# A change to a kernel

A Trainium2 kernel in raw Bass. Each change is traced through the code before it is run; then its result is given, and at the end why.

## The inputs

The reference program's inputs, by name, type and shape:

~~~text
L0_attn_inp: float32 [4, 2048, 512]
L0_attn_W_in: float32 [512, 2048]
L0_attn_conv_w: float32 [4, 1, 1024]
L0_attn_conv_b: float32 [1024]
L0_attn_W_x: float32 [1024, 32]
L0_attn_W_dt: float32 [1024, 1024]
L0_attn_b_dt: float32 [1024]
L0_attn_W_out: float32 [1024, 512]
L0_attn_A: float32 [1024, 16]
L0_attn_D: float32 [1024]
L0_ffn_W_r: float32 [512, 512]
L0_ffn_W_k: float32 [512, 512]
L0_ffn_W_v: float32 [512, 512]
L0_ffn_mu_r: float32 [512]
L0_ffn_mu_k: float32 [512]
~~~

## The kernel

This version passes the check below. Parts that the changes do not touch are left out, as marked.

~~~python
from contextlib import ExitStack
import concourse.bass as bass
from concourse import mybir
F32 = mybir.dt.float32
F32R = mybir.dt.float32r
ALU = mybir.AluOpType
ACT = mybir.ActivationFunctionType
P = 128
BATCH, SEQ, DM = 4, 2048, 512
DI, DS, KC = 1024, 16, 4
EPS = 1e-5
NB = DM // P
ND = DI // P
PAD_L, PAD_R = 1, 2
FT = 512
FJ = FT // P
FC = SEQ // FT
NX = FC
T = 256
TJ = T // P
TH = T + PAD_L + PAD_R
MC = SEQ // T
SG = 4
NG = DS // SG
NU = NG * ND
NH = 4
NM = 2
NL = 4
ROW = SEQ + PAD_L + PAD_R
TAIL = T + TH
def ffn_phase(nc, name, x_in, w_r, w_k, w_v, mu_r, mu_k, out, hT_pad=None):
    mixer = hT_pad is not None
    x_v = x_in.rearrange("b (c j p) d -> (b c) p j d", c=FC, p=P)
    out_v = out.rearrange("b (c j p) d -> (b c) p j d", c=FC, p=P)
    with ExitStack() as ctx:
        def sb(n, shape, dt=F32):
            return ctx.enter_context(nc.sbuf_tensor(f"{name}_{n}", shape, dt))
        def sem(n):
            return ctx.enter_context(nc.semaphore(f"{name}_{n}"))
# ... lines 40 to 42 left out
        mu = sb("mu", [P, 2, NB])
        half = sb("half", [P, FJ])
        x = sb("x", [P, NX, FJ, DM])
        stats = sb("stats", [P, FJ, 6])
# ... lines 47 to 66 left out
        ps_kr = [ctx.enter_context(nc.psum_tensor(f"{name}_ps_kr{n}", [P, 512], F32)) for n in range(2)]
        ps_v = [ctx.enter_context(nc.psum_tensor(f"{name}_ps_v{n}", [P, 512], F32)) for n in range(2)]
        ps_t = [ctx.enter_context(nc.psum_tensor(f"{name}_ps_t{n}", [P, 512], F32)) for n in range(2)]
# ... lines 70 to 104 left out
        def over_chunks(eng, prologue, body):
            if prologue:
                prologue()
            with eng.Fori(0, BATCH - 1) as b:
                for c in range(FC):
                    body(b, c, FC * b + c, 0)
            for c in range(FC):
                body(BATCH - 1, c, FC * (BATCH - 1) + c, FC - c)
        def norms_before_2(i, left):
            return 2 * i + 3 - {1: 2, 2: 1}.get(left, 0)
        @block.sync
        def _(sp):
# ... lines 117 to 131 left out
            def body(b, c, i, left):
                sp.wait_ge(s_xs if mixer else s_x1, i + 1)
                sp.dma_start(out_v[i], x[:, c]).then_inc(s_out, 16)
                if left == 0:
                    sp.wait_ge(s_out, 16 * (i + 1))
                    sp.dma_start(x[:, c], x_v[i + NX]).then_inc(s_x[c], 16)
                if mixer:
                    sp.wait_ge(s_t2c, NB * (i + 1))
                    sp.dma_start(hT_pad[:, :, bass.ds(ROW * b + PAD_L + c * FT, FT)], h2T[:, :, 0:FT]).then_inc(s_ht, 16)
# ... lines 141 to 145 left out
        def _(pool):
            nc.gpsimd.memset(ident[:, :], 0.0).then_inc(s_id, 1)
            nc.gpsimd.memset(half[:, :], -0.5).then_inc(s_id, 1)
            pool.wait_ge(s_id, 2)
            nc.gpsimd.affine_select(out=ident[:, :], in_=ident[:, :], compare_op=ALU.not_equal, fill=1.0,
# ... lines 151 to 153 left out
            def power(which, k):
                pool.wait_ge(s_ve, k + 1)
                nc.gpsimd.tensor_tensor(rstd[:, which], ve[:, which], half[:, :], ALU.pow).then_inc(s_rs, 1)
            def shift(i, slot):
                pool.wait_ge(s_tc, NB * (i + 1))
                pool.wait_ge(s_prev, i + 1)
                if not (isinstance(i, int) and i == 0):
                    pool.wait_ge(s_xr, i)
                nc.gpsimd.tensor_tensor(dsh[:, :, :], xhT[:, slot, :, 1:FT + 1], xhT[:, slot, :, 0:FT],
                                        ALU.subtract).then_inc(s_dsh, 1)
            def prologue():
                power(0, 0)
                shift(0, 0)
                power(0, 1)
                shift(1, 1)
                power(0, 2)
            def body(b, c, i, left):
                if left == 0 or left > 2:
                    shift(i + 2, c % 2)
                if mixer:
                    power(1, norms_before_2(i, left))
                    pool.wait_ge(s_h2, FJ * (i + 1))
                    nc.gpsimd.tensor_tensor(x[:, c], x[:, c], h2[:, :, :], ALU.add).then_inc(s_xs, 1)
                if left == 0 or left > 3:
                    power(0, norms_before_2(i, left) + 1 if mixer else i + 3)
            over_chunks(pool, prologue, body)
        @block.scalar
        def _(act):
            def copy_weights():
                for g in range(3 * NB):
                    act.wait_ge(s_wt, g + 1)
                    nc.scalar.activation(w_hi[:, g // NB, g % NB, :], ps_t[g % 2][:, :], ACT.Copy).then_inc(s_wh, 1)
            def copy_xhT(i, slot, seq_start):
                if not (isinstance(i, int) and i < 2):
                    act.wait_ge(s_xr, i - 1)
                if seq_start:
                    nc.scalar.activation(xhT[:, slot, :, 0], ident[:, 0:NB], ACT.Copy, scale=0.0).then_inc(s_prev, 1)
                else:
                    act.wait_ge(s_tc, NB * i)
                    nc.scalar.activation(xhT[:, slot, :, 0], xhT[:, 1 - slot, :, FT], ACT.Copy).then_inc(s_prev, 1)
                for f in range(NB):
                    act.wait_ge(s_t, NB * i + f + 1)
                    nc.scalar.activation(xhT[:, slot, f, 1:FT + 1], ps_t[f % 2][:, :], ACT.Copy).then_inc(s_tc, 1)
            def high_xk(i):
                if not (isinstance(i, int) and i == 0):
                    act.wait_ge(s_kr, 2 * NB * i - NB)
                act.wait_ge(s_mk, NB * (i + 1))
                nc.scalar.activation(xk_hi[:, :, :], mix[:, :, :], ACT.Copy).then_inc(s_hi, 1)
            def high_xr(i):
                if not (isinstance(i, int) and i == 0):
                    act.wait_ge(s_kr, 2 * NB * i)
                act.wait_ge(s_mr, NB * (i + 1))
                nc.scalar.activation(xr_hi[:, :, :], mix[:, :, :], ACT.Copy).then_inc(s_hi, 1)
            def copy_k(i):
                for d in range(NB):
                    act.wait_ge(s_kr, 2 * NB * i + d + 1)
                    nc.scalar.activation(ka[:, d, :], ps_kr[d % 2][:, :], ACT.Relu).then_inc(s_kre, 1)
                    act.wait_ge(s_kre, 2 * NB * i + d + 1)
                    nc.scalar.activation(ka[:, d, :], ka[:, d, :], ACT.Square).then_inc(s_sq, 1)
                    act.wait_ge(s_sq, NB * i + d + 1)
                    nc.scalar.activation(ka_hi[:, d, :], ka[:, d, :], ACT.Copy).then_inc(s_relu, 1)
            def copy_r(i):
                if not (isinstance(i, int) and i == 0):
                    act.wait_ge(s_x1, i)
                for j in range(FJ):
                    act.wait_ge(s_kr, 2 * NB * i + NB + j + 1)
                    nc.scalar.activation(rt[:, j, :], ps_kr[j % 2][:, :], ACT.Tanh, scale=0.5).then_inc(s_kre, 1)
            def prologue():
                act.wait_ge(s_id, 3)
                copy_weights()
                copy_xhT(0, 0, True)
                high_xk(0)
                high_xr(0)
                copy_k(0)
                copy_xhT(1, 1, False)
                high_xk(1)
                copy_r(0)
                high_xr(1)
            def body(b, c, i, left):
                if left == 0 or left > 2:
                    copy_xhT(i + 2, c % 2, c + 2 == FC)
                if left == 0 or left > 1:
                    copy_k(i + 1)
                if mixer:
                    act.wait_ge(s_ht, (2 * BATCH + 1) * 16 + 16 * i)
                    for f in range(NB):
                        act.wait_ge(s_t2, NB * i + f + 1)
                        nc.scalar.activation(h2T[:, f, 0:FT], ps_t[f % 2][:, :], ACT.Copy).then_inc(s_t2c, 1)
                if left == 0 or left > 2:
                    high_xk(i + 2)
                if left == 0 or left > 1:
                    copy_r(i + 1)
                if left == 0 or left > 2:
                    high_xr(i + 2)
            over_chunks(act, prologue, body)
        @block.vector
        def _(dve):
            V = nc.vector
            def norm(which, src, dst, k, done, before):
                st = 2 * FJ * k
                for j in range(FJ):
# ... lines 255 to 266 left out
            def norm1(i, slot, k, nth):
                dve.wait_ge(s_x[slot], 16 * nth)
                def free():
                    if not (isinstance(i, int) and i == 0):
                        dve.wait_ge(s_t, NB * i)
                norm(0, x[:, slot], hx, k, s_hx, free)
# ... lines 273 to 283 left out
            def mixed_k(i, slot):
                mixed(i, slot, 1, xk_lo, xk_hi, s_mk, s_xk)
            def mixed_r(i, slot):
                mixed(i, slot, 0, xr_lo, xr_hi, s_mr, s_xr)
            def split_k(i):
                for d in range(NB):
                    dve.wait_ge(s_relu, NB * i + d + 1)
                    V.tensor_tensor(ka_lo[:, d, :], ka[:, d, :], ka_hi[:, d, :].bitcast(F32),
                                    ALU.subtract).then_inc(s_ka, 1)
# ... lines 293 to 305 left out
            def body(b, c, i, left):
                for j in range(FJ):
                    dve.wait_ge(s_v, FJ * i + j + 1)
                    dve.wait_ge(s_kre, 2 * NB * i + NB + j + 1)
                    V.scalar_tensor_tensor(out=rt[:, j, :], in0=rt[:, j, :], scalar=1.0, in1=ps_v[j % 2][:, :],
                                           op0=ALU.add, op1=ALU.mult).then_inc(s_vt, 1)
                dve.wait_ge(s_vt, FJ * (i + 1))
                for j in range(FJ):
                    ins = V.scalar_tensor_tensor(out=x[:, c, j, :], in0=rt[:, j, :], scalar=0.25,
                                                 in1=x[:, c, j, :], op0=ALU.mult, op1=ALU.add)
                ins.then_inc(s_x1, 1)
                if mixer:
                    dve.wait_ge(s_x1, i + 1)
                    def free():
                        if left in (1, 2):
                            dve.wait_ge(s_t2, NB * i)
                            dve.wait_ge(s_xs, i)
                    norm(1, x[:, c], h2, norms_before_2(i, left), s_h2, free)
                if left == 0 or left > 1:
                    split_k(i + 1)
                if left == 0 or left > 2:
                    mixed_k(i + 2, c % 2)
                if left == 0 or left > 3:
                    nth = (b if c + 3 < FC else b + 1) + 1
                    norm1(i + 3, (c + 3) % NX, norms_before_2(i, left) + 1 if mixer else i + 3, nth)
                if left == 0 or left > 2:
                    mixed_r(i + 2, c % 2)
            over_chunks(dve, None, body)
        @block.tensor
        def _(pe):
            M = nc.tensor
            def turn_weights():
                for g in range(3 * NB):
                    if g >= 2:
                        pe.wait_ge(s_wc, g - 1)
                    for o in range(NB):
                        ins = M.transpose(ps_t[g % 2][:, o * P:(o + 1) * P],
                                          w_nat[g // NB][:, o, (g % NB) * P:(g % NB + 1) * P], ident[:, :])
                    ins.then_inc(s_wt, 1)
            def turn(i, src, ready, done, copied_before):
                pe.wait_ge(ready, FJ * (i + 1))
                for f in range(NB):
                    copied_before(f)
                    for j in range(FJ):
                        ins = M.transpose(ps_t[f % 2][:, j * P:(j + 1) * P], src[:, j, f * P:(f + 1) * P], ident[:, :])
                    ins.then_inc(done, 1)
            def turn1(i):
                def bank(f):
                    if f >= 2:
                        pe.wait_ge(s_tc, NB * i + f - 1)
                    elif mixer and not (isinstance(i, int) and i < 3):
                        pe.wait_ge(s_t2c, NB * (i - 2))
                    elif isinstance(i, int) and i == 0:
                        pe.wait_ge(s_wc, 3 * NB)
                    else:
                        pe.wait_ge(s_tc, NB * i)
                turn(i, hx, s_hx, s_t, bank)
            def turn2(i):
                def bank(f):
                    if f >= 2:
                        pe.wait_ge(s_t2c, NB * i + f - 1)
                    elif isinstance(i, int) and i >= BATCH * FC - 2:
                        pe.wait_ge(s_tc, NB * BATCH * FC)
                        if i == BATCH * FC - 1:
                            pe.wait_ge(s_t2c, NB * i)
                    else:
                        pe.wait_ge(s_tc, NB * (i + 3))
                turn(i, h2, s_h2, s_t2, bank)
            def bank_free(n, first):
                if not (first and n < 2):
                    pe.wait_ge(s_kre, n - 1)
            def split_product(ps, terms):
                last = len(terms) - 1
                for n, (a_hi, a_lo, b_hi, b_lo) in enumerate(terms):
                    M.matmul(ps, a_hi, b_lo, start=(n == 0), stop=False)
                    M.matmul(ps, a_hi, b_hi, start=False, stop=False)
                    ins = M.matmul(ps, a_lo, b_hi, start=False, stop=(n == last))
                return ins
            def k_products(i):
                pe.wait_ge(s_xk, i + 1)
                for d in range(NB):
                    bank_free(2 * NB * i + d, isinstance(i, int) and i == 0 and d < 2)
                    o = slice(d * P, (d + 1) * P)
                    ins = split_product(ps_kr[d % 2][:, :], [
                        (w_hi[:, 1, f, o], w_lo[:, 1, f, o], xk_hi[:, f, :], xk_lo[:, f, :]) for f in range(NB)])
                    ins.then_inc(s_kr, 1)
            def r_products(i):
                pe.wait_ge(s_xr, i + 1)
                for j in range(FJ):
                    bank_free(2 * NB * i + NB + j, False)
                    t = slice(j * P, (j + 1) * P)
                    ins = split_product(ps_kr[j % 2][:, :], [
                        (xr_hi[:, f, t], xr_lo[:, f, t], w_hi[:, 0, f, :], w_lo[:, 0, f, :]) for f in range(NB)])
                    ins.then_inc(s_kr, 1)
            def v_products(i, c):
                pe.wait_ge(s_ka, NB * (i + 1))
                for j in range(FJ):
                    if j >= 2 or not (c == 0):
                        pe.wait_ge(s_vt, FJ * i + (j - 1 if j >= 2 else 0))
                    t = slice(j * P, (j + 1) * P)
                    ins = split_product(ps_v[j % 2][:, :], [
                        (ka_hi[:, d, t], ka_lo[:, d, t], w_hi[:, 2, d, :], w_lo[:, 2, d, :]) for d in range(NB)])
                    ins.then_inc(s_v, 1)
            def prologue():
                pe.wait_ge(s_id, 3)
                pe.wait_ge(s_w, 5 * 16)
                turn_weights()
                turn1(0)
                k_products(0)
                turn1(1)
                r_products(0)
            def body(b, c, i, left):
                if left == 0 or left > 2:
                    turn1(i + 2)
                v_products(i, c)
                if left == 0 or left > 1:
                    k_products(i + 1)
                if mixer:
                    turn2(i)
                if left == 0 or left > 1:
                    r_products(i + 1)
            over_chunks(pe, prologue, body)
def bcast(ap, n):
    return ap.unsqueeze(1).to_broadcast([ap.shape[0], n, ap.shape[1]])
def mixer_phase(nc, hT_pad, xs_in, w_in, conv_w, conv_b, w_x, w_dt, b_dt, w_out, a_mat, d_vec, bc_dram, out):
    xs_v = xs_in.rearrange("b (c j p) d -> (b c) p j d", c=MC, p=P)
    out_v = out.rearrange("b (c j p) d -> (b c) p j d", c=MC, p=P)
    LAST = BATCH * MC - 1
    with ExitStack() as ctx:
        def sb(n, shape):
            return ctx.enter_context(nc.sbuf_tensor(f"mx_{n}", shape, F32))
        def sem(n):
            return ctx.enter_context(nc.semaphore(f"mx_{n}"))
# ... lines 439 to 445 left out
        bdt = sb("bdt", [P, ND])
        a_sb = sb("a", [P, ND, DS])
        d_sb = sb("d", [P, ND])
        hst = sb("hst", [P, ND, DS])
# ... lines 450 to 452 left out
        en = sb("en", [P, 2, T])
        dl = sb("dl", [P, NL, T])
        du = sb("du", [P, 2, T])
        zs = sb("zs", [P, 2, T])
        gy = sb("gy", [P, 2, T])
        bs = sb("bs", [P, NG, SG, T])
        cs = sb("cs", [P, NG, SG, T])
        bc = sb("bc", [2 * DS, T])
        dbu = sb("dbu", [P, NM, SG, T])
        hp = sb("hp", [P, NH, SG, T])
        xo = sb("xo", [P, TJ, DM])
        ps_y = [ctx.enter_context(nc.psum_tensor(f"mx_ps_y{n}", [P, 512], F32)) for n in range(2)]
        ps_da = [ctx.enter_context(nc.psum_tensor(f"mx_ps_da{n}", [P, 2, T], F32)) for n in range(2)]
        ps_o = [ctx.enter_context(nc.psum_tensor(f"mx_ps_o{n}", [P, DM], F32)) for n in range(TJ)]
        ps_m = [ctx.enter_context(nc.psum_tensor(f"mx_ps_m{n}", [P, 512], F32)) for n in range(2)]
        s_id = sem("ident_made")
        s_w = sem("weights_loaded")
        s_mean = sem("w_in_mean")
        s_cen = sem("w_in_centred")
        s_prep = sem("weights_scaled")
        s_ht = [sem(f"hT_loaded{n}") for n in range(2)]
# ... lines 474 to 481 left out
        s_ct = sem("conv_tanh")
        s_u = sem("u_ready")
        s_bc = sem("bc_copied")
        s_bcd = sem("bc_stored")
# ... lines 486 to 491 left out
        s_dl = sem("delta_ready")
        s_du = sem("du_ready")
        s_m1 = sem("dbu_ready")
        s_da = sem("da_ready")
        s_sc = sem("scanned")
        s_m2 = sem("hc_ready")
        s_pr = sem("pairs_added")
# ... lines 499 to 505 left out
        s_o = sem("out_ready")
        s_out = sem("out_stored")
        s_rst = sem("state_zeroed")
        block = ctx.enter_context(nc.Block())
        mean_w = hp[:, 0, 0, 0:P]
        AT = {
            "in": [n - NU for n in (2, 4, 6, 8, 11, 14, 17, 20)],
            "bc": [24 - NU],
            "dt": [NG * b - 2 * NG - 1 for b in range(ND)],
            "gate": [NG * b + 1 for b in range(ND)],
        }
        AT["dt0"] = [n - 1 for n in AT["dt"]]
        DT_EARLY = 4
        YG_AT = [NG * b + NG + 3 for b in range(ND)]
        OUT_AT = [n + 1 for n in YG_AT]
        EVAC_AT = [OUT_AT[-1] + 1]
        TAP, TANH, SILU = 1, 2, 2
        GATE, COPY = 1, 1
        RELU, EXP = 1, 1
        LOG_AT = [AT["dt"][b] + 2 for b in range(1, ND, 2)]
        PAIR_LAG, SUM_LAG = 2, 3
        PAIRED = [n % NG != 0 for n in range(NU)]
        def due(units, n, i, lag=0):
            shifts = (1, 0) if is0(i) else (1, 0, -1)
            return [(b, s) for s in shifts for b, at in enumerate(units) if at + lag == n - NU * s]
        def is0(i):
            return isinstance(i, int) and i == 0
        order = []
        for n in range(NU):
            for kind, units in (("bc", "bc"), ("gate", "gate"), ("in", "in"), ("dt", "dt0")):
                order += [(kind, b, s) for b, s in due(AT[units], n, 0)]
        first_order = [(kind, b) for kind, units in (("in", "in"), ("bc", "bc"), ("dt", "dt0"))
                       for b, at in enumerate(AT[units]) if at < 0]
        def shift(kind, b):
            return 1 if AT[kind][b] < 0 else 0
        def bank(kind, b, c, cp):
            s = shift(kind, b)
            if is0(c) and s:
                return ps_m[first_order.index((kind, b)) % 2]
            return ps_m[(len(first_order) + len(order) * ((cp - s) % 2) + order.index((kind, b, s))) % 2]
        def over_chunks(eng, prologue, body, sequence=None, epilogue=None):
            if prologue:
                prologue()
            if sequence:
                sequence(0)
            body(0, 0)
            body(1, 1)
            with eng.Fori(1, MC // 2) as c2:
                for par in range(2):
                    body(2 * c2 + par, par)
            with eng.Fori(1, BATCH) as b:
                if sequence:
                    sequence(b)
                with eng.Fori(0, MC // 2) as c2:
                    for par in range(2):
                        body(MC * b + 2 * c2 + par, par)
            if epilogue:
                epilogue()
        @block.sync
        def _(sp):
# ... lines 566 to 577 left out
            def load_hT(b, c, par):
                sp.dma_start(hT[:, par], hT_pad[:, :, bass.ds(ROW * b + T * c, TH)]).then_inc(s_ht[par], 16)
            def spread(g, dst, done, first):
                rows = bc_dram[first + SG * g:first + SG * (g + 1), :].rearrange("s t -> (s t)")
                sp.dma_start(dst[:, g].rearrange("p s t -> p (s t)"),
                             rows.unsqueeze(0).to_broadcast([P, SG * T])).then_inc(done[g], 16)
            def store_bc(i):
                sp.wait_ge(s_bc, 16 * (i + 1))
                sp.dma_start(bc_dram[:, :], bc[:, :]).then_inc(s_bcd, 16)
                sp.wait_ge(s_bcd, 16 * (i + 1))
            def chunk(i, par, b_next, c_next):
# ... lines 589 to 592 left out
                for g in range(NG):
                    sp.wait_ge(s_m1, NU * i + NU - NG + g + 1)
                    spread(g, bs, s_bl, 0)
                    sp.wait_ge(s_m2, NU * i + NU - NG + g + 1)
                    spread(g, cs, s_cl, DS)
                    if g == 0:
# ... lines 599 to 608 left out
            def last_pair(b):
                for par in range(2):
                    chunk(MC * b + MC - 2 + par, par, b + 1, par)
# ... lines 612 to 617 left out
            with sp.Fori(1, BATCH) as b:
# ... lines 619 to 621 left out
                last_pair(b)
            sp.wait_ge(s_out, 16 * (LAST + 1))
        @block.gpsimd
        def _(pool):
            G = nc.gpsimd
# ... lines 627 to 631 left out
            def pairs(c, n):
                if PAIRED[n]:
                    k = n % NH
                    pool.wait_ge(s_m2, NU * c + n + 1)
                    G.tensor_tensor(hp[:, k, 0:2, :], hp[:, k, 0:2, :], hp[:, k, 2:4, :], ALU.add).then_inc(s_pr, 1)
            def body(i, par):
                for n in range(NU):
                    b, g = divmod(n, NG)
                    if g == 0:
                        pool.wait_ge(s_dl, ND * i + b + 1)
                        G.tensor_tensor(du[:, b % 2, :], dl[:, b % NL, :], u[:, par, b, :], ALU.mult).then_inc(s_du, 1)
                    if b == 0:
                        pool.wait_ge(s_bl[g], 16 * (i + 1))
                    if g == 0:
                        pool.wait_ge(s_du, ND * i + b + 1)
                    if not (is0(i) and n < NM):
                        pool.wait_ge(s_sc, 2 * NU * i + 2 * (n - NM + 1))
                    G.tensor_tensor(dbu[:, n % NM], bs[:, g], bcast(du[:, b % 2, :], SG), ALU.mult).then_inc(s_m1, 1)
                    if n >= PAIR_LAG:
                        pairs(i, n - PAIR_LAG)
                    elif not is0(i):
                        pairs(i - 1, NU + n - PAIR_LAG)
            over_chunks(pool, None, body, None, lambda: [pairs(LAST, n) for n in range(NU - PAIR_LAG, NU)])
        @block.scalar
        def _(act):
            A = nc.scalar
            def tap0(c, cp, b):
                act.wait_ge(s_pi, ND * c + b + 1)
                A.activation(u[:, cp, b, :], bank("in", b, c, cp)[:, 0:T], ACT.Identity, scale=cw[:, 0, b:b + 1],
                             bias=cb[:, b:b + 1]).then_inc(s_c0, 1)
            def conv_tanh(c, cp, b):
                act.wait_ge(s_cq, ND * c + b + 1)
                A.activation(ct[:, b % 2, :], u[:, cp, b, :], ACT.Tanh).then_inc(s_ct, 1)
            def copy_bc(c, cp):
                act.wait_ge(s_pb, c + 1)
                if not is0(c):
                    act.wait_ge(s_bcd, 16 * c)
                A.activation(bc[:, :], bank("bc", 0, c, cp)[0:2 * DS, 0:T], ACT.Copy).then_inc(s_bc, 16)
            def relu(c, cp, b):
                ps = bank("dt", b, c, cp)[:, 0:T]
                act.wait_ge(s_pd, ND * c + b + 1)
                A.activation(en[:, b % 2, :], ps, ACT.Abs, bias=bdt[:, b:b + 1]).then_inc(s_abs, 1)
                A.activation(dl[:, b % NL, :], ps, ACT.Relu, bias=bdt[:, b:b + 1]).then_inc(s_rl, 1)
            def exp_neg(c, b):
                act.wait_ge(s_abs, ND * c + b + 1)
                A.activation(en[:, b % 2, :], en[:, b % 2, :], ACT.Exp, scale=-1.0).then_inc(s_en, 1)
            def log(c, pair):
                act.wait_ge(s_en, ND * c + 2 * pair + 2)
                A.activation(en[:, :, :], en[:, :, :], ACT.Ln, bias=1.0).then_inc(s_sp, 1)
            def gate_tanh(c, cp, b):
                act.wait_ge(s_pz, ND * c + b + 1)
                if b >= 2 or not is0(c):
                    act.wait_ge(s_g, ND * c + b - 1)
                A.activation(zs[:, b % 2, :], bank("gate", b, c, cp)[:, 0:T], ACT.Tanh, scale=0.5).then_inc(s_zt, 1)
            def prologue():
                act.wait_ge(s_w, 16 * 9)
                act.wait_ge(s_prep, 3)
                for b in range(ND):
                    tap0(0, 0, b)
                    conv_tanh(0, 0, b)
                copy_bc(0, 0)
                A.preload_act_table_set("natural_log_exp_and_others")
                for b in range(2):
                    relu(0, 0, b)
                    exp_neg(0, b)
                log(0, 0)
                A.preload_act_table_set("exp_and_others")
            def body(i, par):
                for n in range(NU):
                    b, g = divmod(n, NG)
                    if g == 0:
                        act.wait_ge(s_dl, ND * i + b + 1)
                    for half in range(2):
                        if not (is0(i) and n == 0):
                            act.wait_ge(s_sc, 2 * NU * i + 2 * n - 1 + half + (1 if n == 0 and half == 0 else 0))
                        for k in range(2):
                            s = SG * g + 2 * half + k
                            ins = A.activation(ps_da[half][:, k, :], dl[:, b % NL, :], ACT.Exp, scale=a_sb[:, b, s:s + 1])
                        ins.then_inc(s_da, 1)
                        if half == 0:
                            for bb, s in due(AT["in"], n, i, TAP):
                                tap0(i + s, (par + s) % 2, bb)
                            for bb, s in due(AT["dt"], n, i, RELU):
                                relu(i + s, (par + s) % 2, bb)
                            for pair, s in due(LOG_AT, n, i):
                                A.preload_act_table_set("natural_log_exp_and_others")
                                log(i + s, pair)
                                A.preload_act_table_set("exp_and_others")
                    for bb, s in due(AT["gate"], n, i, GATE):
                        gate_tanh(i + s, (par + s) % 2, bb)
                    for bb, s in due(AT["in"], n, i, TANH):
                        conv_tanh(i + s, (par + s) % 2, bb)
                    for bb, s in due(AT["bc"], n, i, COPY):
                        copy_bc(i + s, (par + s) % 2)
                    for bb, s in due(AT["dt"], n, i, EXP):
                        exp_neg(i + s, bb)
            over_chunks(act, prologue, body)
        @block.vector
        def _(dve):
            V = nc.vector
# ... lines 732 to 743 left out
            def conv(c, cp, b, step):
                q = u[:, cp, b, :]
                if step == 1:
                    dve.wait_ge(s_c0, ND * c + b + 1)
                else:
                    dve.wait_ge(s_cv, (KC - 2) * (ND * c + b) + step - 1)
                V.scalar_tensor_tensor(out=q, in0=bank("in", b, c, cp)[:, step:step + T], scalar=cw[:, step, b:b + 1],
                                       in1=q, op0=ALU.mult, op1=ALU.add).then_inc(s_cq if step == KC - 1 else s_cv, 1)
            def silu(c, cp, b):
                dve.wait_ge(s_ct, ND * c + b + 1)
                q = u[:, cp, b, :]
                V.scalar_tensor_tensor(out=q, in0=ct[:, b % 2, :], scalar=1.0, in1=q,
                                       op0=ALU.add, op1=ALU.mult).then_inc(s_u, 1)
            def add_log(c, pair):
                d = dl[:, 2 * pair % NL:2 * pair % NL + 2, :]
                dve.wait_ge(s_sp, ND // 2 * c + pair + 1)
                V.tensor_tensor(d, d, en[:, :, :], ALU.add).then_inc(s_dl, 2)
            def gate(c, cp, b):
                dve.wait_ge(s_zt, ND * c + b + 1)
                z = zs[:, b % 2, :]
                V.scalar_tensor_tensor(out=z, in0=z, scalar=1.0, in1=bank("gate", b, c, cp)[:, 0:T],
                                       op0=ALU.add, op1=ALU.mult).then_inc(s_zs, 1)
            def gated(c, cp, b):
                y = gy[:, b % 2, :]
                dve.wait_ge(s_r, NU * c + NG * (b + 1))
                if b >= 2 or not is0(c):
                    dve.wait_ge(s_po, ND * c + b - 1)
                V.scalar_tensor_tensor(out=y, in0=u[:, cp, b, :], scalar=d_sb[:, b:b + 1],
                                       in1=ps_y[b % 2][:, 0:T], op0=ALU.mult, op1=ALU.add).then_inc(s_yd, 1)
                dve.wait_ge(s_zs, ND * c + b + 1)
                dve.wait_ge(s_yd, ND * c + b + 1)
                V.tensor_tensor(y, y, zs[:, b % 2, :], ALU.mult).then_inc(s_g, 1)
            def residual(c):
                dve.wait_ge(s_po, ND * (c + 1))
                dve.wait_ge(s_x, 16 * (c + 1))
                for j in range(TJ):
                    ins = V.tensor_tensor(xo[:, j, :], ps_o[j][:, :], xo[:, j, :], ALU.add)
                ins.then_inc(s_o, 1)
            def keep(c, n):
                b, g = divmod(n, NG)
                dve.wait_ge(s_sc, 2 * (NU * c + n + 1))
                V.tensor_copy(hst[:, b, SG * g:SG * (g + 1)], hp[:, n % NH, :, T - 1]).then_inc(s_st, 1)
            def times_c(c, n):
                b, g = divmod(n, NG)
                if b == 0:
                    dve.wait_ge(s_cl[g], 16 * (c + 1))
                h = hp[:, n % NH]
                dve.wait_ge(s_st, NU * c + n + 1)
                V.tensor_tensor(h, h, cs[:, g], ALU.mult).then_inc(s_m2, 1)
            def scans(i, n, half):
                b, g = divmod(n, NG)
                dve.wait_ge(s_da, 2 * (NU * i + n) + half + 1)
                for k in range(2):
                    s = 2 * half + k
                    ins = V.tensor_tensor_scan(hp[:, n % NH, s, :], ps_da[half][:, k, :], dbu[:, n % NM, s, :],
                                               hst[:, b, SG * g + s:SG * g + s + 1], ALU.mult, ALU.add)
                ins.then_inc(s_sc, 1)
            def prologue():
                weights()
                for b in range(ND):
                    for step in range(1, KC):
                        conv(0, 0, b, step)
                    silu(0, 0, b)
                add_log(0, 0)
            seq = {}
            def sequence(b):
                if not is0(b):
                    dve.wait_ge(s_st, NU * MC * b)
                V.memset(hst[:, :, :], 0.0).then_inc(s_rst, 1)
                seq["now"] = b
            def finish(i, par, n):
                for b, s in due(AT["in"], n, i, SILU):
                    silu(i + s, (par + s) % 2, b)
                for b, s in due(AT["gate"], n, i, GATE):
                    gate(i + s, (par + s) % 2, b)
                for pair, s in due(LOG_AT, n, i):
                    add_log(i + s, pair)
                for b, s in due(YG_AT, n, i):
                    gated(i + s, (par + s) % 2, b)
                for _, s in due(EVAC_AT, n, i):
                    residual(i + s)
            def body(i, par):
                for n in range(NU):
                    steps = [[] for _ in range(KC)]
                    for b, s in due(AT["in"], n, i, TAP):
                        for step in range(1, KC):
                            steps[step].append(lambda b=b, s=s, step=step: conv(i + s, (par + s) % 2, b, step))
                    if n == 0:
                        if not is0(i):
                            dve.wait_ge(s_st, NU * i)
                        dve.wait_ge(s_rst, seq["now"] + 1)
                    dve.wait_ge(s_m1, NU * i + n + 1)
                    if not (is0(i) and n < NH):
                        dve.wait_ge(s_r, NU * i + n - NH + 1)
                    scans(i, n, 0)
                    if n > 0:
                        keep(i, n - 1)
                    for step in steps[1]:
                        step()
                    scans(i, n, 1)
                    for step in steps[2]:
                        step()
                    if n > 0:
                        times_c(i, n - 1)
                    elif not is0(i):
                        times_c(i - 1, NU - 1)
                    for step in steps[3]:
                        step()
                    finish(i, par, n)
                keep(i, NU - 1)
            def epilogue():
                times_c(LAST, NU - 1)
                for b, at in enumerate(YG_AT):
                    if at >= NU:
                        gated(LAST, LAST % 2, b)
                residual(LAST)
            over_chunks(dve, prologue, body, sequence, epilogue)
        @block.tensor
        def _(pe):
            M = nc.tensor
            def evacuated(kind, b, c):
                if kind == "in":
                    pe.wait_ge(s_cq, ND * c + b + 1)
                elif kind == "bc":
                    pe.wait_ge(s_bc, 16 * (c + 1))
                elif kind == "dt":
                    pe.wait_ge(s_rl, ND * c + b + 1)
                else:
                    pe.wait_ge(s_zs, ND * c + b + 1)
            def bank_free(kind, b, c):
                s = shift(kind, b)
                if is0(c) and s:
                    at = first_order.index((kind, b))
                    if at >= 2:
                        evacuated(*first_order[at - 2], 0)
                    else:
                        pe.wait_ge(s_cen, 2 * DI // 512)
                    return
                i, at = c - s, order.index((kind, b, s))
                if at >= 2:
                    before = order[at - 2]
                    evacuated(before[0], before[1], i + before[2])
                elif is0(i):
                    evacuated(*first_order[at - 2], 0)
                else:
                    before = order[at - 2]
                    evacuated(before[0], before[1], i - 1 + before[2])
            def input_product(c, cp, b):
                bank_free("in", b, c)
                if b == 0:
                    pe.wait_ge(s_ht[cp], 8 * (c - cp) + 16)
                ps = bank("in", b, c, cp)
                for f in range(NB):
                    ins = M.matmul(ps[:, 0:TH], w_in_sb[:, f, b * P:(b + 1) * P], hT[:, cp, f, :],
                                   start=(f == 0), stop=(f == NB - 1))
                ins.then_inc(s_pi, 1)
            def gate_product(c, cp, b):
                bank_free("gate", b, c)
                ps = bank("gate", b, c, cp)
                for f in range(NB):
                    ins = M.matmul(ps[:, 0:T], w_in_sb[:, f, DI + b * P:DI + (b + 1) * P], hT[:, cp, f, PAD_L:PAD_L + T],
                                   start=(f == 0), stop=(f == NB - 1))
                ins.then_inc(s_pz, 1)
            def bc_product(c, cp):
                bank_free("bc", 0, c)
                pe.wait_ge(s_u, ND * (c + 1))
                for k in range(ND):
                    ins = M.matmul(bank("bc", 0, c, cp)[0:2 * DS, 0:T], w_x_sb[:, k, :], u[:, cp, k, :],
                                   start=(k == 0), stop=(k == ND - 1))
                ins.then_inc(s_pb, 1)
            def dt_products(c, cp, b, ks):
                if ks[0] == 0:
                    bank_free("dt", b, c)
                    pe.wait_ge(s_u, ND * (c + 1))
                for k in ks:
                    ins = M.matmul(bank("dt", b, c, cp)[:, 0:T], w_dt_sb[:, k, b * P:(b + 1) * P],
                                   u[:, cp, k, :], start=(k == 0), stop=(k == ND - 1), skip_group_check=True)
                if ks[-1] == ND - 1:
                    ins.then_inc(s_pd, 1)
            def out_product(c, b):
                pe.wait_ge(s_g, ND * c + b + 1)
                if b == 0 and not is0(c):
                    pe.wait_ge(s_o, c)
                for j in range(TJ):
                    ins = M.matmul(ps_o[j][:, :], gy[:, b % 2, j * P:(j + 1) * P], w_out_sb[:, b, :],
                                   start=(b == 0), stop=(b == ND - 1), skip_group_check=True)
                ins.then_inc(s_po, 1)
            def sum_states(c, n):
                b, g = divmod(n, NG)
                if g == 0 and (b >= 2 or not is0(c)):
                    pe.wait_ge(s_yd, ND * c + b - 1)
                if PAIRED[n]:
                    pe.wait_ge(s_pr, sum(PAIRED) * c + sum(PAIRED[:n + 1]))
                else:
                    pe.wait_ge(s_m2, NU * c + n + 1)
                states = SG // 2 if PAIRED[n] else SG
                for k in range(states):
                    ins = M.matmul(ps_y[b % 2][:, 0:T], ident[:, :], hp[:, n % NH, k, :],
                                   start=(g == 0 and k == 0), stop=(g == NG - 1 and k == states - 1),
                                   skip_group_check=True)
                ins.then_inc(s_r, 1)
            def prologue():
                pe.wait_ge(s_id, 3)
                pe.wait_ge(s_w, 16 * 9)
                for c in range(2 * DI // 512):
                    if c >= 2:
                        pe.wait_ge(s_cen, c - 1)
                    for f in range(NB):
                        ins = M.matmul(ps_m[c % 2][:, :], mean_w, w_in_sb[:, f, 512 * c:512 * (c + 1)],
                                       start=(f == 0), stop=(f == NB - 1))
                    ins.then_inc(s_mean, 1)
                pe.wait_ge(s_prep, 3)
                for kind, b in first_order:
                    if kind == "in":
                        input_product(0, 0, b)
                    elif kind == "bc":
                        bc_product(0, 0)
                    else:
                        dt_products(0, 0, b, range(ND))
            def body(i, par):
                for n in range(NU):
                    if n >= SUM_LAG:
                        sum_states(i, n - SUM_LAG)
                    elif not is0(i):
                        sum_states(i - 1, NU + n - SUM_LAG)
                    for b, s in due(OUT_AT, n, i):
                        out_product(i + s, b)
                    for b, s in due(AT["dt"], n, i):
                        dt_products(i + s, (par + s) % 2, b, range(DT_EARLY, ND))
                    for b, s in due(AT["bc"], n, i):
                        bc_product(i + s, (par + s) % 2)
                    for b, s in due(AT["gate"], n, i):
                        gate_product(i + s, (par + s) % 2, b)
                    for b, s in due(AT["in"], n, i):
                        input_product(i + s, (par + s) % 2, b)
                    for b, s in due(AT["dt0"], n, i):
                        dt_products(i + s, (par + s) % 2, b, range(DT_EARLY))
            def epilogue():
                for n in range(NU, NU + NG + SUM_LAG + 2):
                    if n - SUM_LAG < NU:
                        sum_states(LAST, n - SUM_LAG)
                    for b, at in enumerate(OUT_AT):
                        if at == n:
                            out_product(LAST, b)
            over_chunks(pe, prologue, body, None, epilogue)
def program(nc, inp, w_in, conv_w, conv_b, w_x, w_dt, b_dt, w_out, a_mat, d_vec, w_r, w_k, w_v, mu_r, mu_k, out):
    xs = nc.dram_tensor("xs_scratch", (BATCH, SEQ, DM), F32).ap()
    x2 = nc.dram_tensor("x2_scratch", (BATCH, SEQ, DM), F32).ap()
    hT_pad = nc.dram_tensor("hT_scratch", (P, NB, BATCH * ROW + TAIL), F32).ap()
    bc_dram = nc.dram_tensor("bc_scratch", (2 * DS, T), F32).ap()
    ffn_phase(nc, "f1", inp, w_r, w_k, w_v, mu_r, mu_k, xs, hT_pad)
    mixer_phase(nc, hT_pad, xs, w_in, conv_w, conv_b, w_x, w_dt, b_dt, w_out, a_mat, d_vec, bc_dram, x2)
    ffn_phase(nc, "f2", x2, w_r, w_k, w_v, mu_r, mu_k, out)
_INS = ["L0_attn_inp", "L0_attn_W_in", "L0_attn_conv_w", "L0_attn_conv_b", "L0_attn_W_x", "L0_attn_W_dt",
        "L0_attn_b_dt", "L0_attn_W_out", "L0_attn_A", "L0_attn_D", "L0_ffn_W_r", "L0_ffn_W_k", "L0_ffn_W_v",
        "L0_ffn_mu_r", "L0_ffn_mu_k"]
def kernel(**inputs):
# ... lines 1001 to 1005 left out
    for name in _INS:
        a = np.ascontiguousarray(inputs[name])
        arrays[f"in_{name}"] = a
        args.append(nc.dram_tensor(f"in_{name}", a.shape, mybir.dt.from_np(a.dtype), kind="ExternalInput").ap())
    args.append(nc.dram_tensor("out_dram", (BATCH, SEQ, DM), F32, kind="ExternalOutput").ap())
# ... lines 1011 to 1014 left out
~~~

## The check

Each version is built for the chip and then run in the instruction-level simulator with its race detector on. The run must end, and the outputs must be finite and agree with the reference within bounds. A version can fail by a data race, a semaphore race, a deadlock, NaN or inf, wrong values, a read of memory that it has not written, or a refusal by the build. The simulator fills memory that was never written with NaN and refuses most reads of bytes that still belong to an earlier tile. The race detector takes semaphore waits and drains, with what follows from them, as order. Queue order serves between TensorE's matmuls and transposes, except in the row-tile case below; on another engine it does not order a compute instruction's write after an earlier compute instruction's read, whatever the distance. It also counts as data races, when nothing orders them, two engines on one PSUM bank and 32-partition quadrant, reads included; two matmuls from different row tiles of one tiling mode into one bank and quadrant; and two Pool instructions in which different Q7 cores both read or both write the same 16 partitions, the cores being counted from each operand's start partition. A wait on an engine's compute instruction covers its earlier compute instructions. Most reads of SBUF or PSUM bytes last written under another tensor's name are refused, padding included.

## Change 1, to the kernel above

~~~diff
--- before.py
+++ after.py
@@ -26,6 +26,8 @@
 NH = 4
 NM = 2
 NL = 4
+NA = 4
+NP = 4
 ROW = SEQ + PAD_L + PAD_R
 TAIL = T + TH
 def ffn_phase(nc, name, x_in, w_r, w_k, w_v, mu_r, mu_k, out, hT_pad=None):
@@ -458,13 +460,13 @@
         bs = sb("bs", [P, NG, SG, T])
         cs = sb("cs", [P, NG, SG, T])
         bc = sb("bc", [2 * DS, T])
+        da = sb("da", [P, NA, SG, T])
         dbu = sb("dbu", [P, NM, SG, T])
         hp = sb("hp", [P, NH, SG, T])
         xo = sb("xo", [P, TJ, DM])
         ps_y = [ctx.enter_context(nc.psum_tensor(f"mx_ps_y{n}", [P, 512], F32)) for n in range(2)]
-        ps_da = [ctx.enter_context(nc.psum_tensor(f"mx_ps_da{n}", [P, 2, T], F32)) for n in range(2)]
         ps_o = [ctx.enter_context(nc.psum_tensor(f"mx_ps_o{n}", [P, DM], F32)) for n in range(TJ)]
-        ps_m = [ctx.enter_context(nc.psum_tensor(f"mx_ps_m{n}", [P, 512], F32)) for n in range(2)]
+        ps_m = [ctx.enter_context(nc.psum_tensor(f"mx_ps_m{n}", [P, 512], F32)) for n in range(NP)]
         s_id = sem("ident_made")
         s_w = sem("weights_loaded")
         s_mean = sem("w_in_mean")
@@ -509,21 +511,21 @@
         block = ctx.enter_context(nc.Block())
         mean_w = hp[:, 0, 0, 0:P]
         AT = {
-            "in": [n - NU for n in (2, 4, 6, 8, 11, 14, 17, 20)],
+            "in": [n - NU for n in (1, 3, 5, 7, 9, 11, 13, 15)],
             "bc": [24 - NU],
-            "dt": [NG * b - 2 * NG - 1 for b in range(ND)],
+            "dt": [NG * b - 3 * NG for b in range(ND)],
             "gate": [NG * b + 1 for b in range(ND)],
         }
         AT["dt0"] = [n - 1 for n in AT["dt"]]
         DT_EARLY = 4
-        YG_AT = [NG * b + NG + 3 for b in range(ND)]
+        YG_AT = [NG * b + NG + 4 for b in range(ND)]
         OUT_AT = [n + 1 for n in YG_AT]
         EVAC_AT = [OUT_AT[-1] + 1]
-        TAP, TANH, SILU = 1, 2, 2
-        GATE, COPY = 1, 1
-        RELU, EXP = 1, 1
-        LOG_AT = [AT["dt"][b] + 2 for b in range(1, ND, 2)]
-        PAIR_LAG, SUM_LAG = 2, 3
+        TAP, TANH, SILU = 2, 4, 4
+        GATE, COPY = 2, 2
+        RELU, EXP, ADD = 2, 2, 1
+        LOG_AT = [AT["dt"][b] + 3 for b in range(1, ND, 2)]
+        PAIR_LAG, SUM_LAG = 2, 4
         PAIRED = [n % NG != 0 for n in range(NU)]
         def due(units, n, i, lag=0):
             shifts = (1, 0) if is0(i) else (1, 0, -1)
@@ -534,15 +536,16 @@
         for n in range(NU):
             for kind, units in (("bc", "bc"), ("gate", "gate"), ("in", "in"), ("dt", "dt0")):
                 order += [(kind, b, s) for b, s in due(AT[units], n, 0)]
+        order.append(("skip", 0, 0))
         first_order = [(kind, b) for kind, units in (("in", "in"), ("bc", "bc"), ("dt", "dt0"))
                        for b, at in enumerate(AT[units]) if at < 0]
         def shift(kind, b):
-            return 1 if AT[kind][b] < 0 else 0
+            return 1 if AT["dt0" if kind == "dt" else kind][b] < 0 else 0
         def bank(kind, b, c, cp):
             s = shift(kind, b)
             if is0(c) and s:
-                return ps_m[first_order.index((kind, b)) % 2]
-            return ps_m[(len(first_order) + len(order) * ((cp - s) % 2) + order.index((kind, b, s))) % 2]
+                return ps_m[first_order.index((kind, b)) % NP]
+            return ps_m[(len(first_order) + len(order) * ((cp - s) % 2) + order.index((kind, b, s))) % NP]
         def over_chunks(eng, prologue, body, sequence=None, epilogue=None):
             if prologue:
                 prologue()
@@ -661,6 +664,8 @@
                              bias=cb[:, b:b + 1]).then_inc(s_c0, 1)
             def conv_tanh(c, cp, b):
                 act.wait_ge(s_cq, ND * c + b + 1)
+                if b >= 2 or not is0(c):
+                    act.wait_ge(s_u, ND * c + b - 1)
                 A.activation(ct[:, b % 2, :], u[:, cp, b, :], ACT.Tanh).then_inc(s_ct, 1)
             def copy_bc(c, cp):
                 act.wait_ge(s_pb, c + 1)
@@ -670,6 +675,8 @@
             def relu(c, cp, b):
                 ps = bank("dt", b, c, cp)[:, 0:T]
                 act.wait_ge(s_pd, ND * c + b + 1)
+                if b % 2 == 0 and not (is0(c) and b == 0):
+                    act.wait_ge(s_dl, ND * c + b)
                 A.activation(en[:, b % 2, :], ps, ACT.Abs, bias=bdt[:, b:b + 1]).then_inc(s_abs, 1)
                 A.activation(dl[:, b % NL, :], ps, ACT.Relu, bias=bdt[:, b:b + 1]).then_inc(s_rl, 1)
             def exp_neg(c, b):
@@ -691,10 +698,13 @@
                     conv_tanh(0, 0, b)
                 copy_bc(0, 0)
                 A.preload_act_table_set("natural_log_exp_and_others")
-                for b in range(2):
-                    relu(0, 0, b)
-                    exp_neg(0, b)
-                log(0, 0)
+                for b in range(ND):
+                    if AT["dt"][b] + RELU < 0:
+                        relu(0, 0, b)
+                    if AT["dt"][b] + EXP < 0:
+                        exp_neg(0, b)
+                    if b % 2 and LOG_AT[b // 2] < 0:
+                        log(0, b // 2)
                 A.preload_act_table_set("exp_and_others")
             def body(i, par):
                 for n in range(NU):
@@ -702,11 +712,11 @@
                     if g == 0:
                         act.wait_ge(s_dl, ND * i + b + 1)
                     for half in range(2):
-                        if not (is0(i) and n == 0):
-                            act.wait_ge(s_sc, 2 * NU * i + 2 * n - 1 + half + (1 if n == 0 and half == 0 else 0))
+                        if half == 0 and not (is0(i) and n < NA):
+                            act.wait_ge(s_sc, 2 * NU * i + 2 * (n - NA + 1))
                         for k in range(2):
                             s = SG * g + 2 * half + k
-                            ins = A.activation(ps_da[half][:, k, :], dl[:, b % NL, :], ACT.Exp, scale=a_sb[:, b, s:s + 1])
+                            ins = A.activation(da[:, n % NA, s % SG, :], dl[:, b % NL, :], ACT.Exp, scale=a_sb[:, b, s:s + 1])
                         ins.then_inc(s_da, 1)
                         if half == 0:
                             for bb, s in due(AT["in"], n, i, TAP):
@@ -716,7 +726,8 @@
                             for pair, s in due(LOG_AT, n, i):
                                 A.preload_act_table_set("natural_log_exp_and_others")
                                 log(i + s, pair)
-                                A.preload_act_table_set("exp_and_others")
+                    if due(LOG_AT, n, i):
+                        A.preload_act_table_set("exp_and_others")
                     for bb, s in due(AT["gate"], n, i, GATE):
                         gate_tanh(i + s, (par + s) % 2, bb)
                     for bb, s in due(AT["in"], n, i, TANH):
@@ -795,7 +806,7 @@
                 dve.wait_ge(s_da, 2 * (NU * i + n) + half + 1)
                 for k in range(2):
                     s = 2 * half + k
-                    ins = V.tensor_tensor_scan(hp[:, n % NH, s, :], ps_da[half][:, k, :], dbu[:, n % NM, s, :],
+                    ins = V.tensor_tensor_scan(hp[:, n % NH, s, :], da[:, n % NA, s, :], dbu[:, n % NM, s, :],
                                                hst[:, b, SG * g + s:SG * g + s + 1], ALU.mult, ALU.add)
                 ins.then_inc(s_sc, 1)
             def prologue():
@@ -804,7 +815,9 @@
                     for step in range(1, KC):
                         conv(0, 0, b, step)
                     silu(0, 0, b)
-                add_log(0, 0)
+                for pair, at in enumerate(LOG_AT):
+                    if at + ADD < 0:
+                        add_log(0, pair)
             seq = {}
             def sequence(b):
                 if not is0(b):
@@ -816,7 +829,7 @@
                     silu(i + s, (par + s) % 2, b)
                 for b, s in due(AT["gate"], n, i, GATE):
                     gate(i + s, (par + s) % 2, b)
-                for pair, s in due(LOG_AT, n, i):
+                for pair, s in due(LOG_AT, n, i, ADD):
                     add_log(i + s, pair)
                 for b, s in due(YG_AT, n, i):
                     gated(i + s, (par + s) % 2, b)
@@ -873,21 +886,21 @@
             def bank_free(kind, b, c):
                 s = shift(kind, b)
                 if is0(c) and s:
-                    at = first_order.index((kind, b))
-                    if at >= 2:
-                        evacuated(*first_order[at - 2], 0)
+                    at = first_order.index((kind, b)) - NP
+                    if at >= 0:
+                        evacuated(*first_order[at], 0)
                     else:
                         pe.wait_ge(s_cen, 2 * DI // 512)
                     return
-                i, at = c - s, order.index((kind, b, s))
-                if at >= 2:
-                    before = order[at - 2]
-                    evacuated(before[0], before[1], i + before[2])
+                i, at = c - s, order.index((kind, b, s)) - NP
+                if order[at][0] == "skip":
+                    at -= NP
+                if at >= 0:
+                    evacuated(order[at][0], order[at][1], i + order[at][2])
                 elif is0(i):
-                    evacuated(*first_order[at - 2], 0)
+                    evacuated(*first_order[at], 0)
                 else:
-                    before = order[at - 2]
-                    evacuated(before[0], before[1], i - 1 + before[2])
+                    evacuated(order[at][0], order[at][1], i - 1 + order[at][2])
             def input_product(c, cp, b):
                 bank_free("in", b, c)
                 if b == 0:
@@ -962,14 +975,11 @@
                         dt_products(0, 0, b, range(ND))
             def body(i, par):
                 for n in range(NU):
-                    if n >= SUM_LAG:
-                        sum_states(i, n - SUM_LAG)
-                    elif not is0(i):
-                        sum_states(i - 1, NU + n - SUM_LAG)
                     for b, s in due(OUT_AT, n, i):
                         out_product(i + s, b)
                     for b, s in due(AT["dt"], n, i):
-                        dt_products(i + s, (par + s) % 2, b, range(DT_EARLY, ND))
+                        if not (is0(i + s) and shift("dt", b)):
+                            dt_products(i + s, (par + s) % 2, b, range(DT_EARLY, ND))
                     for b, s in due(AT["bc"], n, i):
                         bc_product(i + s, (par + s) % 2)
                     for b, s in due(AT["gate"], n, i):
@@ -978,13 +988,17 @@
                         input_product(i + s, (par + s) % 2, b)
                     for b, s in due(AT["dt0"], n, i):
                         dt_products(i + s, (par + s) % 2, b, range(DT_EARLY))
+                    if n >= SUM_LAG:
+                        sum_states(i, n - SUM_LAG)
+                    elif not is0(i):
+                        sum_states(i - 1, NU + n - SUM_LAG)
             def epilogue():
                 for n in range(NU, NU + NG + SUM_LAG + 2):
-                    if n - SUM_LAG < NU:
-                        sum_states(LAST, n - SUM_LAG)
                     for b, at in enumerate(OUT_AT):
                         if at == n:
                             out_product(LAST, b)
+                    if n - SUM_LAG < NU:
+                        sum_states(LAST, n - SUM_LAG)
             over_chunks(pe, prologue, body, None, epilogue)
 def program(nc, inp, w_in, conv_w, conv_b, w_x, w_dt, b_dt, w_out, a_mat, d_vec, w_r, w_k, w_v, mu_r, mu_k, out):
     xs = nc.dram_tensor("xs_scratch", (BATCH, SEQ, DM), F32).ap()
~~~

### Trace

1. Hunks in order.
 - Constants: NA=4 and NP=4.
 - Tensors: `da` [P,4,4,256] F32 replaces `ps_da`, and `ps_m` grows from 2 to NP banks.
 - Schedule: `AT`, `YG_AT`, the lags, `ADD` and `LOG_AT` change.
 - `order` gains a ("skip",0,0) entry. `shift` tests "dt0" for dt. `bank` works modulo NP.
 - ScalarE: new waits in `conv_tanh` (s_u) and `relu` (s_dl). The prologue loops. The exponentials write `da` with one s_sc wait at half 0. The table reload moves.
 - VectorE: scans read `da`, and add_log gets lag ADD.
 - TensorE: `bank_free` looks NP back, the early dt of chunk 0 is guarded, and `sum_states` moves behind the products.

2. Space and legality. PSUM holds ps_y 2, ps_o 2 and ps_m 4 banks, which is 8 of 8 and fits. `da` adds 4*4*256*4 = 16384 bytes per partition, while the SBUF total rests partly on left-out declarations and cannot be formed. An ACTIVATE from SBUF to SBUF and a scan with SBUF inputs starting at partition 0 are legal. Index `s % SG` equals 2*half+k, the same one the scan reads, so every `da` byte read has been written by ScalarE.

3. Numbers. NU=32.
 - in = -31,-29,...,-17; bc = -8; gate = 1,5,...,29.
 - dt = -12,-8,-4,0,4,8,12,16; dt0 = -13,-9,-5,-1,3,7,11,15.
 - LOG_AT = -5,3,11,19.
 - YG_AT = 8..36, OUT_AT = 9..37, EVAC = 38.
 `first_order` is in0..in7 (0-7), bc (8), dt0..dt3 (9-12): 13 entries. `order` holds 25 products plus skip = 26. Two bodies take 52 slots, a multiple of 4, so the bank rotation closes across parities and sequences.

4. Does `da` get overwritten early? At n the exponentials wait for s_sc >= 2*(NU*i+n-3), so scan n-4 is done. For i=0, n=4 that is 2, meaning both halves of scan 0. The ring is closed by that line.

5. Do the prologues agree? ScalarE does relu and exp_neg for b=0,1,2 (dt+2 = -10,-6,-2) and log pair 0. `relu(0,0,2)` waits for s_dl >= 2, given by VectorE's prologue `add_log(0,0)`, which waits for s_sp >= 1 from that log. No cycle. The b=3 relu and exp come at n=2 of body 0, log pair 1 at n=3 with s_en >= 4, and add_log pair 1 at n=4. TensorE's prologue makes dt0..dt3 in full, and the guard `not (is0(i + s) and shift("dt", b))` stops a second dt3 at n=0.

6. Bank of each early product in body 0. In n order, `order` begins: n=1 gate0, in0; n=3 in1, dt4; n=5 gate1, in2. Bank = (13+position) % 4, so gate0 is 1, in0 is 2, in1 is 3 and dt4 is (16)%4 = 0. The last user of bank 0 is `first_order[12]`, dt3 of chunk 0, since 12%4 = 0.

7. Does `bank_free` wait for that user?
 - gate0: at = -4, so first_order[9], dt0, s_rl >= 1.
 - in0: at = -3, dt1, s_rl >= 2.
 - in1: at = -2, dt2, s_rl >= 3.
 - dt4: position 3, at = -1. `order[-1][0] == "skip"` holds, so `at -= NP` gives -5. Then `elif is0(i): evacuated(*first_order[at], 0)` takes first_order[-5] = first_order[8] = ("bc",0), which waits for s_bc >= 16.
 The skip slot lies at the end of a body, and none stands between `first_order` and body 0. For body 0 the right entry was first_order[-1], dt3, needing s_rl >= 4. The wait issued was already met in the prologue, where dt3 itself waited for the same bc copy.

8. Could another wait order it? The reader is `relu(0,0,3)`, two ACTIVATEs on ps_m[0], issued by ScalarE at n=2 after the exponentials of n=0,1 and the first half of n=2, with s_pd >= 4. TensorE before dt4 in body 0 waits for s_rl >= 1,2,3, s_ht[1] >= 16, s_u >= 8 and s_bc >= 16. `sum_states` starts only at n=4. The chunk 1 input load sits in left-out sync lines, but its wait appears on in0 and a load of a fresh slot has no printed link to relu 3. The value s_rl = 3 comes in ScalarE's prologue, before exp_neg(2), the table load and the body. So TensorE can write bank 0 with `start=(k == 0)` while ScalarE has yet to read dt3's product or is reading it. The Trainium skill's PSUM page says such an access from two engines to one bank and quadrant is a collision, not an arbitrated stall. The suspicion stands as a fault.

9. Later bodies: position 3 of body i>0 looks 8 back past the skip, order[21] of body i-1, which is the true previous user of that bank. The branch is right there, so only body 0 is wrong.

10. A second place: `dl` slot 3. For i>0, `relu` with b=3 falls at n=2 and writes dl[3], last read by ScalarE's own exponentials of the previous body at n=31. At n=2 the s_sc wait is 2*NU*i - 2, so scans up to n=30 only. The b odd case has no s_dl wait, and s_pd of dt3 comes from TensorE at n=0, ahead of any sum beyond state 27. The s_dl wait at n=0 reaches pair 0's add at n=28. No printed wait covers the n=31 read, and queue order on ScalarE does not order that write. This looks like another race, met later. For b=4 the new s_dl wait closes it, because add_log pair 1 follows scan 4.

11. Deadlock check. VectorE at n waits for s_r from TensorE at n. TensorE products at n wait for evacuations at most at n-1 (dt7 at n=15 needs relu 6 at ScalarE n=14; in7 needs conv at VectorE n=13). out_product at 9 follows gated at 8, which needs state sum 3 at TensorE n=7. No cycle appears.

12. Weighing. The missing s_rl >= 4 before dt4 in body 0 is unordered on every schedule and is met first. The dl[3] overwrite comes in a later body. Overwritten dt3 values could also give wrong numbers, but the race detector should report the bank access earlier. The forecast is a data race on ps_m[0] between TensorE's dt4 product and ScalarE's relu of dt3, chunk 0.

Verdict before the run: it fails with a data race (chance of passing: 3 in 100).

### Result

The version failed with a data race.

~~~text
PsumBankConflict: PSUM bank conflict (core 0): PE WRITE(mx_ps_m0) and the earlier Activation READ(mx_ps_m0) both use PSUM bank 4, partitions 0-31, and nothing orders them: the earlier instruction is Activation instruction #483 and engine PE is only synchronized with Activation instructions through #470.
Prior Instruction I-5687 : ACT Activation out=[dt.float32@mx_dl_set+768:[[1024, 128], [1, 256]]] in=[dt.float32@mx_ps_m0_set:[[512, 128], [1, 256]], dt.float32@mx_bdt_set+3:[[8, 128], [1, 1]], 1, 0] func=ActivationFunctionType.Relu  update:S[mx_dt_relu]++1
Current Instruction I-12769 :  PE Matmult wait:S[mx_u_ready]>=8 out=[dt.float32@mx_ps_m0_set:[[512, 128], [1, 256]]] in=[dt.float32@mx_u_set:[[4096, 128], [1, 256]], dt.float32@mx_w_dt_set+512:[[8192, 128], [1, 128]]] start_tensor_calc=True stop_tensor_calc=False tile_size=(128, 128) tile_position=(0, 0) 
~~~

## Trying a fix

Steps 7 and 8 hold: PE's dt4 product writes mx_ps_m0 after s_rl >= 3, while ACT #483 is dt3's Relu; PE is synchronized through #470. Body 0 must not jump the skip. Step 10's dl gap and a deadlock missed by step 11 need mending too.

~~~diff
--- before.py
+++ after.py
@@ -678,4 +678,6 @@
                 if b % 2 == 0 and not (is0(c) and b == 0):
                     act.wait_ge(s_dl, ND * c + b)
+                if b >= NL or not is0(c):
+                    act.wait_ge(s_da, 2 * NG * (ND * c + b - NL + 1))
                 A.activation(en[:, b % 2, :], ps, ACT.Abs, bias=bdt[:, b:b + 1]).then_inc(s_abs, 1)
                 A.activation(dl[:, b % NL, :], ps, ACT.Relu, bias=bdt[:, b:b + 1]).then_inc(s_rl, 1)
@@ -894,5 +896,5 @@
                     return
                 i, at = c - s, order.index((kind, b, s)) - NP
-                if order[at][0] == "skip":
+                if order[at][0] == "skip" and not is0(i):
                     at -= NP
                 if at >= 0:
@@ -987,10 +989,10 @@
                     for b, s in due(AT["in"], n, i):
                         input_product(i + s, (par + s) % 2, b)
-                    for b, s in due(AT["dt0"], n, i):
-                        dt_products(i + s, (par + s) % 2, b, range(DT_EARLY))
                     if n >= SUM_LAG:
                         sum_states(i, n - SUM_LAG)
                     elif not is0(i):
                         sum_states(i - 1, NU + n - SUM_LAG)
+                    for b, s in due(AT["dt0"], n, i):
+                        dt_products(i + s, (par + s) % 2, b, range(DT_EARLY))
             def epilogue():
                 for n in range(NU, NU + NG + SUM_LAG + 2):
~~~

dt4 now waits for s_rl >= 4. At n=19, dt0 needs silu 7 from VectorE's n=19, which needs state 15's sum; that sum now precedes dt0. The s_da wait orders relu's dl writes, b=1 at n=26 included, after the exponentials that last read the slot. It counts only earlier ScalarE work, so it adds no cycle. The left-out sync lines, timed for the old schedule, remain the main risk. Chance of passing: 82 in 100.

The patched version passed the check.

The run confirms that the three hunks together pass; the patched version was not run on a chip. The bank wait cures the reported fault: dt4 now waits for dt3's Relu. No run tested the `s_da` wait or the move of `sum_states` alone, so no run proves either needed. By the printed lines the move is needed, since without it the deadlock told below remains. The move gives up a part of the change: the early dt products again follow the sum of the same n. The forecast's remark on the sync lines guesses at left-out code.

## Why change 1 failed

The deciding rule, in the message and in the Trainium skill's PSUM page, is that two engines on one bank and quadrant need an order. By that page the chip raises an error and colliding reads mostly return wrong data. TensorE could also overwrite dt3's product before it is read. Either could give wrong results on a chip, and the overwrite needs no overlap in time; no chip run is shown.

Before the change, `order` had no skip slot, and a negative position in body 0 went straight to `first_order[at - 2]`, the true last user of the bank.

The trace in hindsight. The forecast was right, and by the real cause. Steps 6 to 8 decided it.

Step 11 is false where it says that no cycle appears. Its bound of n-1 holds for the bank evacuations, but it leaves out the `s_u` wait in `dt_products`. dt0 of the next chunk, at n=19, waits for `silu` of b=7, which VectorE does at the end of n=19. VectorE's scan there waits for state 15's sum, which TensorE issues at n=19 behind that dt0. This deadlock follows from the printed lines, but the failing run stopped before it.

That run does not test step 10 either. Recounted, `relu` of b=3 at n=2 has s_sc >= 64*i - 2, which covers scans only through n=30, while `dl[3]` is read by the exponentials of n=31. No printed wait covers that read, so the second race is likely. Step 10 looks only at i>0 and slot 3: `relu` of b=1 for chunk 1, at n=26 of body 0, has the same gap to the exponentials of n=23. The patched version closes both with the `s_da` wait.

Step 2's SBUF total and step 8's input load rested on left-out lines.

To carry over. When a rotating bank schedule gains a padding slot, work out the previous user of each bank for the first products after the prologue separately from the steady state, and check what a negative Python index selects in each list. When a block moves behind others in a loop body, recheck each wait between engines that falls in the same iteration.
